# A change to a kernel

A Trainium2 kernel in raw Bass. Each change is traced through the code before it is run; then its result is given, and at the end why.

## The inputs

From the reference program:

~~~python
kernel_name = 'mk_xattn_ffn_d1_seqx_r4_6fd75a'
~~~

The reference program's inputs, by name, type and shape:

~~~text
x: float32 [1, 2048, 256]
ctx_1024: float32 [1, 1601, 256]
mask_BxS2_bk0: bool [1, 1601]
L0_xattn_ln_x_g: float32 [256]
L0_xattn_ln_x_b: float32 [256]
L0_xattn_ln_l_g: float32 [256]
L0_xattn_ln_l_b: float32 [256]
L0_xattn_q_gamma: float32 [64]
L0_xattn_k_gamma: float32 [64]
L0_xattn_W_q: float32 [256, 256]
L0_xattn_W_kv: float32 [256, 512]
L0_xattn_W_out: float32 [256, 256]
L0_xattn_b_out: float32 [256]
L0_ffn_w1: float32 [1024, 256]
L0_ffn_conv_w: float32 [1024, 1, 3]
L0_ffn_conv_b: float32 [1024]
L0_ffn_w2: float32 [256, 1024]
~~~

## The kernel

This version passes the check below. Parts that the changes do not touch are left out, as marked.

~~~python
from contextlib import ExitStack
import numpy as np
import concourse.bass as bass
from concourse import mybir
ALU = mybir.AluOpType
ACT = mybir.ActivationFunctionType
AX = mybir.AxisListType
F32 = mybir.dt.float32
F16 = mybir.dt.float16
BF16 = mybir.dt.bfloat16
I32 = mybir.dt.int32
U8 = mybir.dt.uint8
P = 128
# ... lines 14 to 25 left out
class Chain:
    def __init__(self, engine, sem, before=0, passed=None):
        self.engine, self.sem, self.before, self.n, self.passed = engine, sem, before, 0, passed
    def __call__(self, instruction):
# ... lines 30 to 32 left out
        if self.passed is not None:
            self.engine.sem_inc(self.passed, 1)
# ... lines 35 to 39 left out
):
    S, D = x.shape[1], x.shape[2]
# ... lines 42 to 45 left out
    HID = w1.shape[0]
    T = S // P
    KD = D // P
    J = HID // P
# ... lines 50 to 64 left out
    FB = 4 * P
    NF = S // FB
    FT = FB // P
# ... lines 68 to 72 left out
    with es:
# ... lines 74 to 77 left out
        sc = [es.enter_context(nc.psum_tensor(f"sc{i}", [P, 2, 512], F32)) for i in range(2)]
        heads = es.enter_context(nc.psum_tensor("heads", [P, 2, 512], F32))
        bx = es.enter_context(nc.psum_tensor("bx", [P, 512], F32))
        by = es.enter_context(nc.psum_tensor("by", [P, 512], F32))
        bank = [sc[0][:, 0, :], sc[0][:, 1, :], sc[1][:, 0, :], sc[1][:, 1, :], heads[:, 0, :], heads[:, 1, :], bx[:, :], by[:, :]]
        xs = sb("xs", [P, NT, D], F32)
# ... lines 84 to 95 left out
        wout = sb("wout", [P, KD, D], F32)
        w1t = sb("w1t", [P, KD, HID], F16)
        w2t = sb("w2t", [P, J, D], F16)
# ... lines 99 to 101 left out
        wout16 = sb("wout16", [P, 2, KD, D], F16)
# ... lines 103 to 105 left out
        cw = sb("cw", [P, J, 3], F32)
        cb = sb("cb", [P, J], F32)
# ... lines 108 to 123 left out
        fu = sb("fu", [P, 4, FT], F32)
        edges = sb("edges", [P, J, 2], F32)
        shifts = sb("shifts", [P, 4], F32)
# ... lines 127 to 133 left out
        z = view(2 * D).rearrange("p (t d) -> p t d", t=2)
# ... lines 135 to 146 left out
        sizes = arena[:, xd0 + 5 * P * 4:xd0 + 5 * P * 4 + HID * D // P // 2]
        y = view(2 * D).rearrange("p (t d) -> p t d", t=2)
        dq16 = view(2 * D).bitcast(F16).rearrange("p (e t d) -> p e t d", e=2, t=2)
        lnrow = cbuf[0:4 * KD, 0:P]
        ot = cbuf[:, 2 * D:4 * D].rearrange("p (t k c) -> p t k c", t=2, k=KD)
        ot16 = cbuf[:, 2 * D:4 * D].bitcast(F16).rearrange("p (w n) -> p w n", w=2)
        probf = prob[:, :, :, :].rearrange("p k e c -> p (k e c)")
        y_late = [y, probf[:, 0:2 * D].rearrange("p (t d) -> p t d", t=2)]
        dq_late = [dq16, probf[:, 2 * D:4 * D].bitcast(F16).rearrange("p (e t d) -> p e t d", e=2, t=2)]
        ot_late = [ot, probf[:, 4 * D:6 * D].rearrange("p (t k c) -> p t k c", t=2, k=KD)]
        qst = dq16[:, 0, :, 0:P]
        kqs = prob[:, 0, 0, :].bitcast(F16).rearrange("p (e c) -> p e c", e=2)
        mqs = prob[:, 0, 1, :]
        mrow = strip[:, :]
        shrow = strip[:, :].bitcast(F16).rearrange("p (h c) -> p h c", h=H)
        w1raw = xs[:, T + J:T + 2 * J, :].rearrange("p j d -> p (j d)")
        w2raw = cbuf[:, 0:KD * HID]
        wlow = [raw_.bitcast(F16) for raw_ in (w1raw, w2raw)]
        kkf = kk[:, :, :, :, :].rearrange("p g t e c -> p (g t e c)").bitcast(F32)
        vf = vs[:, :].bitcast(F32)
        ct = [f[:, n * J * FB:(n + 1) * J * FB].rearrange("p (j c) -> p j c", j=J) for f, n in ((kkf, 0), (kkf, 1), (vf, 0))]
        qf = qq[:, :, :, :].rearrange("p e g s -> p (e g s)").bitcast(F32)
        uf = [qf[:, n * HID:(n + 1) * HID] for n in range(2)]
        uq = [qf[:, 2 * HID + n * HID // 2:2 * HID + (n + 1) * HID // 2].bitcast(F16) for n in range(2)]
        ores = [cbuf[:, (2 + n) * BT * D:(3 + n) * BT * D].rearrange("p (t d) -> p t d", t=BT) for n in range(2)]
        probh = arena[:, 0:QUAD * 2 * CHUNK].bitcast(BF16).rearrange("p (k e c two) -> p k e c two", k=QUAD, e=2, two=2)[:, :, :, :, 1]
        names = """ln_in ln_ps ln_ready w_norm w_rest w_values w_proj mask_in row_zero w_ffn pairs_in ident_ready consts zero_ready count_step
            count_ready scale_ready limit_ready max_ps max_step max_taken qst_ready kq_ready shift_col shift_ps
            shift_ready kb_ready col_in stats_step rstd_step rstd_ready z_ready zt_ready
            lnt_ready v_ps proj_ready raw_ready vhi_ready vlo_ready sq_ready ss_ready rms_ready qkn_ready
            qkt_ready kh_ready kl_ready qh_ready ql_ready wabs_ready wsum_ps wmean_step
# ... lines 178 to 184 stand in the diff
        scores_ready = [sem(f"scores_ready{j}") for j in range(QUAD)]
        exp_done = [sem(f"exp_done{j}") for j in range(QUAD)]
        rest_ready = [sem(f"rest_ready{j}") for j in range(QUAD)]
        k_staged = [sem(f"k_staged{i}") for i in range(2)]
        q_staged = [sem(f"q_staged{i}") for i in range(HP)]
        late_step = [sem(f"late_step{i}") for i in range(2)]
        late_normed = [sem(f"late_normed{i}") for i in range(2)]
        late_inverse = [sem(f"late_inverse{i}") for i in range(2)]
        late_rounded = [sem(f"late_rounded{i}") for i in range(2)]
        stored = [sem(f"stored{i}") for i in range(2)]
        block = es.enter_context(nc.Block())
        pq = bank[0].rearrange("p (g t c) -> p g t c", g=HP, t=2)
        zt = bank[1].rearrange("p (k t c) -> p k t c", k=KD, t=2)
        pqk = [[bank[2], bank[3]], [bank[6], bank[7]]]
        pv = bank[4].rearrange("p (t h d) -> p t h d", t=2, h=H)
        pk = bank[5].rearrange("p (t g c) -> p t g c", t=2, g=HP)
        pk_late = [bank[7].rearrange("p (t g c) -> p t g c", t=2, g=HP), bank[6].rearrange("p (t g c) -> p t g c", t=2, g=HP)]
        hb = [bank[2], bank[3], bank[6]]
# ... lines 203 to 219 stand in the diff
            return s["uq_ready"], m + 1 - sum(k < m for k in by_dve)
        def turned_before(n, t):
            m = n * FT + t
            if n < NF - 1:
                return m - 2
            return (-1, m - 3, m - 3, m - 3)[t]
        BY_POOL = (NF - 1) * FT - 1
        def steps_before(m):
            return m + max(0, m - BY_POOL)
        def wait(engine, name, value):
            if not isinstance(value, int) or value > 0:
                engine.wait_ge(s[name] if isinstance(name, str) else name, value)
        def quads_of(engine):
            engine.wait_ge(s["count_ready"], 1)
            return engine.value_load(counti[64:65, 0:1], min_val=1, max_val=CP // 2) + XP // 2
        def unsafe(engine):
            engine.wait_ge(s["limit_ready"], 1)
            return engine.value_load(counti[64:65, 1:2], min_val=0, max_val=1)
        def first_projections(engine, turn, finish, last=None):
            L, C = "latent", "context"
# ... lines 240 to 267 left out
        def _(sp):
# ... lines 269 to 298 left out
            def stage_keys(g, n, i, first=False):
                for pr in range(2):
                    if not first:
                        wait(sp, scores_ready[2 * pr + 1], n)
                        sp.sem_inc(s["passed"], 1)
# ... lines 304 to 313 left out
            def load_weights():
                sp.dma_start(w1raw.rearrange("p (j d) -> p j d", j=J), w1.rearrange("(j p) d -> p j d", p=P)).then_inc(s["w_ffn"], 16)
# ... lines 316 to 322 left out
            with sp.If(nq > XP // 2 + 1):
                sp.wait_ge(s["ss_ready"], nq * 4)
                sp.sem_inc(s["passed"], 1)
# ... lines 326 to 329 left out
            sp.sem_inc(s["passed"], 1)
# ... lines 331 to 350 left out
            for n in range(NB - 1):
                sp.wait_ge(s["res_ready"], n * BT + BT)
                sp.dma_start(outt[:, n * BT:(n + 1) * BT, :], ores[n % 2]).then_inc(stored[n % 2], 16)
            for t in range(BT):
                sp.wait_ge(s["res_ready"], (NB - 1) * BT + t + 1)
# ... lines 356 to 359 left out
        def _(pool):
# ... lines 361 to 370 left out
            g.memset(shifts[:, 0:1], ROUND_HALF).then_inc(s["consts"], 1)
            g.memset(shifts[:, 1:2], -HALF_AT).then_inc(s["consts"], 1)
            g.memset(shifts[:, 2:3], ROUND).then_inc(s["consts"], 1)
            g.memset(shifts[:, 3:4], -1.0).then_inc(s["consts"], 1)
            pool.wait_ge(s["consts"], 7)
            def norm_scale(n, kind):
                wait(pool, "stats_step", 4 * n + 4)
                wait(pool, "z_ready", n)
                pool.sem_inc(s["passed"], 1)
# ... lines 380 to 384 left out
                pool.sem_inc(s["passed"], 1)
# ... lines 386 to 391 left out
            def bias_to_rows(n):
                row = b_out.rearrange("(a t d) -> a t d", a=1, t=1)
                pool.wait_ge(s["z_ready"], n + 1)
                pool.dma_start(xs[:, 2 * n:2 * n + 2, :], row.to_broadcast([P, 2, D]), accum_op=ALU.add).then_inc(s["bias_in"], 16)
# ... lines 396 to 404 left out
            def prep_scale(b, cols=slice(0, 2)):
                pool.wait_ge(s["prep_step"], 4 * b + 4)
                pool.sem_inc(s["passed"], 1)
                step = Chain(pool, s["rstd2_step"], b, s["passed"])
                step(g.tensor_scalar(frs[:, 0, cols], fmv[:, cols, 1], LN_EPS, None, ALU.add))
                g.tensor_tensor(frs[:, 1, cols], frs[:, 0, cols], halves[:, 0:2], ALU.pow).then_inc(s["rstd2_ready"], 1)
            def inverse_scale(m, t):
                pool.wait_ge(s["scale_step"], steps_before(m) + 1)
                g.tensor_scalar(fu[:, 1, t:t + 1], fu[:, 0, t:t + 1], QUANT_EPS, 1.0 / 127.0, ALU.max, ALU.mult).then_inc(s["scale_pool"], 1)
                pool.wait_ge(s["scale_pool"], m + 1)
                g.tensor_tensor(fu[:, 2, t:t + 1], fu[:, 1, t:t + 1], shifts[:, 3:4], ALU.pow).then_inc(s["uscale_ready"], 1)
            def scale_back(n, t):
                m = n * FT + t
                if m < BY_POOL:
                    inverse_scale(m, t)
                else:
                    pool.wait_ge(s["scale_step"], steps_before(m) + 2)
                wait(pool, "res_ready", m - FT + 1)
                g.tensor_tensor(fu[:, 3, t:t + 1], fu[:, 1, t:t + 1], wmean[:, 1:2], ALU.mult).then_inc(s["scale_back"], 1)
# ... lines 424 to 437 left out
            for n in range(NF):
                for t in range(FT):
                    scale_back(n, t)
        @block.vector
        def _(dve):
# ... lines 443 to 474 left out
            def stats(n):
                if isinstance(n, int):
                    dve.wait_ge((d_x + d_c)[n], 16)
                elif not isinstance(n, int) and n.max_val < XP:
# ... lines 479 to 481 left out
                dve.sem_inc(s["passed"], 1)
                for t in range(2):
                    e.bn_stats(st[:, t, :], token_tile(n, t)).then_inc(s["stats_step"], 1)
                for t in range(2):
                    dve.wait_ge(s["stats_step"], n * 4 + 2)
                    dve.sem_inc(s["passed"], 1)
# ... lines 488 to 557 left out
            def settle(value):
                if not isinstance(value, int):
                    dve.sem_inc(s["passed"], 1)
# ... lines 561 to 575 left out
            def weights_mean():
# ... lines 577 to 579 left out
                step(e.tensor_scalar(wmean[:, 0:2], wmean[:, 2:4], 1.0 / (HID * D), QUANT_EPS, ALU.mult, ALU.max))
# ... lines 581 to 626 left out
            def row_normed(b):
# ... lines 628 to 631 left out
                last.then_inc(s["row_step"], 1)
            def row_largest(b):
                dve.wait_ge(s["row_step"], 7 * b + 1)
                e.tensor_reduce(fq[:, 0, 0:2], y, AX.X, ALU.max, apply_absolute_value=True).then_inc(s["row_step"], 1)
            def row_scale(b):
                dve.wait_ge(s["row_step"], 7 * b + 2)
                e.tensor_scalar(fq[:, 1, 0:2], fq[:, 0, 0:2], QUANT_EPS, 1.0 / 127.0, ALU.max, ALU.mult).then_inc(s["row_step"], 1)
            def row_inverse(b):
                dve.wait_ge(s["row_step"], 7 * b + 3)
                e.reciprocal(fq[:, 2, 0:2], fq[:, 1, 0:2]).then_inc(s["row_step"], 1)
            def row_rounded(b):
                dve.wait_ge(s["row_step"], 7 * b + 4)
# ... lines 644 to 646 left out
                last.then_inc(s["row_step"], 1)
            def row_scaled_back(b):
                dve.wait_ge(s["row_step"], 7 * b + 5)
# ... lines 650 to 652 left out
                last.then_inc(s["row_step"], 1)
            def row_high(b):
                dve.wait_ge(s["row_step"], 7 * b + 6)
                wait(dve, "xd_ps", b)
                e.tensor_copy(dq16[:, 0, :, :], y).then_inc(s["row_step"], 1)
            def row_low(b):
                dve.wait_ge(s["row_step"], 7 * b + 7)
                e.tensor_tensor(dq16[:, 1, :, :], y, dq16[:, 0, :, :], ALU.subtract).then_inc(s["dq_ready"], 1)
# ... lines 661 to 698 left out
            def first_two_units(nq):
# ... lines 700 to 716 left out
                e.memset(xd[:, :, :, S + 1:S + 2], 0.0).then_inc(s["pad_done"], 1)
# ... lines 718 to 732 left out
            def left_tap(n, j):
                dve.wait_ge(s["center_ready"], n * J + j + 1)
                c = ct[n % 3][:, j, 1:FB]
                e.scalar_tensor_tensor(out=c, in0=hb[(n * J + j) % 3][:, 0:FB - 1], scalar=cw[:, j, 0:1], in1=c,
                                       op0=ALU.mult, op1=ALU.add).then_inc(s["left_ready"], 1)
            def right_tap(n, j):
                dve.wait_ge(s["left_ready"], n * J + j + 1)
                c = ct[n % 3][:, j, 0:FB - 1]
                e.scalar_tensor_tensor(out=c, in0=hb[(n * J + j) % 3][:, 1:FB], scalar=cw[:, j, 2:3], in1=c,
                                       op0=ALU.mult, op1=ALU.add).then_inc(s["taps_done"], 1)
            def edge_products(n):
                dve.wait_ge(s["edge_ps"], n + 1)
                e.tensor_tensor(edges[:, :, :], edge_bank(n), cw[:, :, 0:3:2], ALU.mult).then_inc(s["edge_step"], 1)
            def edge_taps(n, k):
                js = slice(2 * k, 2 * k + 2)
                dve.wait_ge(s["edge_step"], n + 1)
                dve.wait_ge(s["taps_done"], n * J + 2 * k + 2)
                c = ct[n % 3][:, js, 0:FB:FB - 1]
                e.tensor_tensor(c, c, edges[:, js, :], ALU.add).then_inc(s["edge_done"], 1)
            def largest(n, t):
                m = n * FT + t
                dve.wait_ge(s["ut_ps"], m + 1)
                e.tensor_reduce(fu[:, 0, t:t + 1], ut[turned(n, t)], AX.X, ALU.max, apply_absolute_value=True).then_inc(s["scale_step"], 1)
# ... lines 756 to 761 stand in the diff
            def result(n, t):
                m = n * FT + t
                dve.wait_ge(s["scale_back"], m + 1)
                dve.wait_ge(s["o_ps"], m + 1)
                wait(dve, stored[m // BT % 2], m // BT // 2 * 16)
                e.scalar_tensor_tensor(out=ores[m // BT % 2][:, m % BT, :], in0=product_bank(n, t), scalar=fu[:, 3, t:t + 1], in1=xs[:, m, :],
                                       op0=ALU.mult, op1=ALU.add).then_inc(s["res_ready"], 1)
            def whole(n, t):
                m = n * FT + t
                dve.wait_ge(s["uqt_ps"], m + 1)
                dve.wait_ge(s["o_ps"], m - 1)
                e.tensor_scalar(uq[t % 2], uqt[turned(n, t)], -HALF_AT, None, ALU.add).then_inc(taken(m)[0], 1)
            def late_shift(i):
                b = NB - 2 + i
                dve.wait_ge(s["rstd2_ready"], b + 1)
                cols = slice(2 * i, 2 * i + 2)
                e.scalar_tensor_tensor(out=fq[:, 1, cols], in0=fmv[:, cols, 0], scalar=-1.0, in1=frs[:, 1, cols], op0=ALU.mult, op1=ALU.mult).then_inc(late_step[i], 1)
            def late_largest(i):
                dve.wait_ge(late_normed[i], 1)
                e.tensor_reduce(fq[:, 0, 2 * i:2 * i + 2], y_late[i], AX.X, ALU.max, apply_absolute_value=True).then_inc(late_step[i], 1)
# ... lines 782 to 799 left out
            def feed_forward():
# ... lines 801 to 843 left out
                for n in range(1, NF):
                    left_tap(n, 0)
                    right_tap(n, 0)
                    if n > 1:
                        result(n - 2, 2)
                    left_tap(n, 1)
                    right_tap(n, 1)
                    largest(n - 1, 0)
# ... lines 852 to 854 left out
                    right_tap(n, 2)
                    left_tap(n, 3)
                    largest(n - 1, 1)
                    right_tap(n, 3)
                    left_tap(n, 4)
                    if n > 1:
                        result(n - 2, 3)
                    right_tap(n, 4)
                    edge_taps(n, 1)
                    left_tap(n, 5)
                    largest(n - 1, 2)
                    right_tap(n, 5)
                    left_tap(n, 6)
                    left_tap(n, 7)
                    right_tap(n, 6)
                    edge_taps(n, 2)
                    right_tap(n, 7)
                    result(n - 1, 0)
                    edge_taps(n, 3)
                    largest(n - 1, 3)
# ... lines 875 to 887 stand in the diff
            with dve.If(quads + look < XP // 2 + 2):
                fixed = XP // 2 + 1
                keys_and_first_quads(fixed)
                first_two_units(fixed)
                for c in range(NCH - 1):
                    for hp in range(HP):
                        unit_with_rows(fixed, c * HP + hp, c, hp)
                feed_forward()
            with dve.Else():
                nq = quads
                projections_left(dve, nq, turn, finish, last_squares)
                with dve.If(look < 1):
                    keys_and_first_quads(nq)
                with dve.Else():
                    last_keys(nq, 0)
                    normed_heads(nq * 2 - 1, H, 1)
                    last_keys(nq, 1)
                    e.memset(mrow[64:65, 0:T * P], SHIFT)
                    e.tensor_scalar(mrow[64:65, T * P:NT * P], mu8[64:65, :], -MASKED, MASKED + SHIFT, ALU.mult, ALU.add)
                    e.memset(y[:, 0, 0:P], 0.0).then_inc(s["max_step"], 1)
                    dve.wait_ge(s["max_step"], 1)
                    for hp in range(HP):
                        with dve.Fori(0, T) as t:
# ... lines 911 to 913 left out
                            for eh in range(2):
                                m = (t + hp * T) * 2 + eh
                                e.memset(largest_score[:, 0:1], -3e38).then_inc(s["max_step"], 1)
                                with dve.Fori(0, nq) as i:
                                    n = nq * m + i
                                    dve.wait_ge(s["max_step"], n + m + 2)
                                    dve.sem_inc(s["passed"], 1)
# ... lines 921 to 925 left out
                                    e.tensor_reduce(largest_score[:, 1:2], bank[0], AX.X, ALU.max).then_inc(s["max_taken"], 1)
# ... lines 927 to 933 left out
                                e.tensor_copy(shrow[0:1, hp * 2 + eh, cols],
                                              bank[1][0:1, 0:P]).then_inc(s["shift_ready"], 1)
# ... lines 936 to 970 left out
        def _(act):
            a_ = nc.scalar
            with nc.allow_non_contiguous_dma(reason="a few hundred numbers, one per partition"):
                for i, (gain, bias) in enumerate(((ln_l_g, ln_l_b), (ln_x_g, ln_x_b))):
                    act.dma_start(lnrow[2 * i * KD:(2 * i + 1) * KD, :], gain.rearrange("(k p) -> k p", p=P)).then_inc(s["ln_in"], 16)
                    act.dma_start(lnrow[(2 * i + 1) * KD:(2 * i + 2) * KD, :], bias.rearrange("(k p) -> k p", p=P)).then_inc(s["ln_in"], 16)
            act.wait_ge(s["consts"], 1)
            a_.activation(largest_score[:, 0:1], halves[:, 0:1], ACT.Exp)
# ... lines 979 to 985 left out
            a_.activation(lng[:, :, :, :].rearrange("p i c k -> p (i c k)"), bank[2][:, 0:4 * KD], ACT.Copy).then_inc(s["ln_ready"], 1)
            act.wait_ge(s["ln_ready"], 1)
            def evacuate(n, g0, par):
                wait(act, "proj_ready", n + 1)
                wait(act, "qkn_ready", n - 1)
                for t in range(2):
                    last = a_.activation(raw[par][:, t, g0:, :], pqk[par][t][:, g0 * DH:].rearrange("p (g d) -> p g d", d=DH), ACT.Copy)
                last.then_inc(s["raw_ready"], 1)
            def gains(n, kind, par):
                wait(act, "zt_ready", n + 1)
                wait(act, "proj_ready", n - 1)
                for k in range(KD):
                    last = a_.activation(lnt[par][:, k, :, :], zt[:, k, :, :], ACT.Identity,
                                         scale=lng[:, kind, 0, k:k + 1], bias=lng[:, kind, 1, k:k + 1])
                last.then_inc(s["lnt_ready"], 1)
            def square(n, g0, par):
                wait(act, "raw_ready", n + 1)
                wait(act, "ss_ready", 2 * n)
                a_.activation(sq[:, :, g0:, :], raw[par][:, :, g0:, :], ACT.Square).then_inc(s["sq_ready"], 1)
            def k_high(n):
                wait(act, "qkt_ready", n + 1)
                a_.activation(kk[:, :, bass.ds(2 * n, 2), 0, :], pk.rearrange("p t g c -> p g t c"), ACT.Copy).then_inc(s["kh_ready"], 1)
            def v_high(n):
                wait(act, "v_ps", n + 1)
                a_.activation(v[:, bass.ds(2 * n, 2), :, 0:DH], pv, ACT.Copy).then_inc(s["vhi_ready"], 1)
            def q_high(n):
                cols = bass.ds(n * 2 * P, 2 * P)
                a_.activation(qh[:, :, cols], pq.rearrange("p g t c -> p g (t c)"),
# ... lines 1014 to 1041 left out
            def settle(value):
                if not isinstance(value, int):
                    act.sem_inc(s["passed"], 1)
# ... lines 1045 to 1051 left out
            def last_high(nq, i):
# ... lines 1053 to 1055 left out
                a_.activation(kk[:, :, bass.ds(2 * n, 2), 0, :], pk_late[i].rearrange("p t g c -> p g t c"), ACT.Copy).then_inc(s["kh_ready"], 1)
            def weights_summed(n):
                act.wait_ge(s["w_ffn"], 32)
                wait(act, "wabs_ready", n)
                half = (w1raw, w2raw)[n // 2][:, n % 2 * (HID * D // P // 2):(n % 2 + 1) * (HID * D // P // 2)]
                a_.activation(sizes, half, ACT.Abs, accum_out=wsum[:, n:n + 1]).then_inc(s["wabs_ready"], 1)
            def weights_rounded(w, half):
                src = (w1raw, w2raw)[w][:, half * (HID * D // P // 2):(half + 1) * (HID * D // P // 2)]
                act.wait_ge(s["wmean_ready"], 2)
                a_.activation(src, src, ACT.Identity, scale=wmean[:, 2 + w:3 + w], bias=shifts[:, 0:1]).then_inc(s["wround_ready"], 1)
            def weights_t(w, half):
                act.wait_ge(s["wt_ps"], w + 1)
                dst = w1t[:, half, :] if w == 0 else w2t[:, half * 4:(half + 1) * 4, :].rearrange("p j d -> p (j d)")
                a_.activation(dst, (bx if half == 0 else by)[:, :].bitcast(F16), ACT.Identity, bias=shifts[:, 1:2]).then_inc(s["wt_ready"], 1)
            def exponential(n, i, j):
                act.wait_ge(scores_ready[j], n + 1)
                settle(n)
                a_.activation(prob[:, j, :, :], sc[(j + 1) % 2][:, :, :], ACT.Exp, bias=kb[:, bass.ds(i * QUAD + j, 1)]).then_inc(exp_done[j], 1)
# ... lines 1074 to 1076 left out
            def heads_high(b):
                act.wait_ge(s["ot_ps"], b + 1)
                a_.activation(ot16[:, 0, :], rows_bank(b)[0], ACT.Copy).then_inc(s["ot_high"], 1)
            def rows_t(b):
                act.wait_ge(s["xd_ps"], b + 1)
                for t in range(2):
                    last = a_.activation(xd[:, :, :, bass.ds(b * 2 * P + t * P + 1, P)],
# ... lines 1084 to 1128 left out
            def center(n, j):
                act.wait_ge(s["h_ps"], n * J + j + 1)
                if n > 2:
                    act.wait_ge(s["ut_ps"], (n - 2) * FT)
                a_.activation(ct[n % 3][:, j, :], hb[(n * J + j) % 3], ACT.Identity, scale=cw[:, j, 1:2],
                              bias=cb[:, j:j + 1]).then_inc(s["center_ready"], 1)
            def center_ahead(n, j):
                if n + j // J < NF:
                    center(n + j // J, j % J)
            def silu(n, k):
                act.wait_ge(s["edge_done"], n * FT + k + 1)
                c = ct[n % 3][:, 2 * k:2 * k + 2, :]
                a_.activation(c, c, ACT.Silu).then_inc(s["u_ready"], 1)
            def quantize(n, t):
                m = n * FT + t
                if m < BY_POOL:
                    act.wait_ge(s["uscale_ready"], m + 1)
                else:
                    act.wait_ge(s["uscale_late"], m + 1 - BY_POOL)
                wait(act, "uqt_ps", m - 1)
                a_.activation(uf[t % 2], ut[turned(n, t)], ACT.Identity, scale=fu[:, 2, t:t + 1], bias=shifts[:, 0:1]).then_inc(s["uf_ready"], 1)
# ... lines 1150 to 1157 stand in the diff
                a_.activation(ot_late[i].rearrange("p t k c -> p (t k c)"), rows_bank(b)[0], ACT.Copy).then_inc(s["ot_ready"], 1)
            def late_norm(i):
                b = NB - 2 + i
                act.wait_ge(late_step[i], 1)
                for t in range(2):
                    c = 2 * i + t
                    last = a_.activation(y_late[i][:, t, :], xs[:, b * 2 + t, :], ACT.Identity, scale=frs[:, 1, c:c + 1], bias=fq[:, 1, c:c + 1])
                last.then_inc(late_normed[i], 1)
            def late_rounding(i):
                act.wait_ge(late_inverse[i], 1)
                for t in range(2):
                    last = a_.activation(y_late[i][:, t, :], y_late[i][:, t, :], ACT.Identity, scale=fq[:, 2, 2 * i + t:2 * i + t + 1], bias=shifts[:, 2:3])
                last.then_inc(late_rounded[i], 1)
            def feed_forward():
                center(0, 0)
                center(0, 1)
                center(0, 2)
                center(0, 3)
                late_heads_t(0)
                late_heads_t(1)
                a_.activation(largest_score[:, 0:1], halves[:, 0:1], ACT.Silu)
# ... lines 1179 to 1195 left out
                for n in range(1, NF):
# ... lines 1197 to 1200 left out
                    whole(n - 1, 0)
                    center_ahead(n, 5)
                    quantize(n - 1, 1)
                    silu(n, 1)
                    center_ahead(n, 6)
                    center_ahead(n, 7)
                    whole(n - 1, 1)
                    quantize(n - 1, 2)
                    silu(n, 2)
                    center_ahead(n, 8)
                    if n < NF - 1:
                        whole(n - 1, 2)
                    silu(n, 3)
                    center_ahead(n, 9)
                    if n < NF - 1:
                        quantize(n - 1, 3)
                    center_ahead(n, 10)
                    if n < NF - 1:
                        whole(n - 1, 3)
                whole(2, 2)
                quantize(2, 3)
# ... lines 1222 to 1228 stand in the diff
            with act.If(quads + look < XP // 2 + 2):
                fixed = XP // 2 + 1
                act.wait_ge(s["kb_ready"], 1)
                exponential(0, 0, 0)
                exponential(0, 0, 1)
                last_high(fixed, 0)
                exponential(0, 0, 2)
                exponential(0, 0, 3)
                exponentials(1, 1)
                last_high(fixed, 1)
                first_two_units(fixed)
                for b in range(HP * (NCH - 1)):
                    unit(fixed, b)
                feed_forward()
            with act.Else():
                nq = quads
                projections_left(act, nq, turn, finish, last_raw)
                last_high(nq, 0)
                act.wait_ge(s["kb_ready"], 1)
                with act.If(look < 1):
# ... lines 1249 to 1261 left out
        def _(pe):
            t_ = nc.tensor
            pe.wait_ge(s["ident_ready"], 3)
            pe.wait_ge(s["consts"], 7)
            def awake(n, b=0):
                for _ in range(n):
                    t_.matmul(bank[b][:, 0:P], ident16[:, :], one16[:, :], start=True, stop=True)
            awake(WAKE // 4)
            pe.wait_ge(s["ln_in"], 16 * 4)
            t_.transpose(bank[2][:, 0:4 * KD], lnrow, ident[0:4 * KD, 0:4 * KD]).then_inc(s["ln_ps"], 1)
            awake(WAKE // 2)
            def transpose_z(n):
                wait(pe, "z_ready", n + 1)
                wait(pe, "lnt_ready", n)
                for k in range(KD):
                    for t in range(2):
                        last = t_.transpose(zt[:, k, t, :], z[:, t, k * P:(k + 1) * P], ident[:, :])
                last.then_inc(s["zt_ready"], 1)
            def project_values(n, par):
# ... lines 1281 to 1286 left out
                for t in range(2):
                    for k in range(KD):
                        last = t_.matmul(pv[:, t, :, :].rearrange("p h d -> p (h d)"), lnt[par][:, k, t, :], wqkv[:, k, 2 * INNER:3 * INNER],
                                         start=(k == 0), stop=(k == KD - 1))
                last.then_inc(s["v_ps"], 1)
            def project(n, kind, par):
# ... lines 1293 to 1297 left out
                for t in range(2):
                    for k in range(KD):
                        last = t_.matmul(pqk[par][t][:, c0:2 * INNER], lnt[par][:, k, t, :], wqkv[:, k, c0:2 * INNER],
                                         start=(k == 0), stop=(k == KD - 1))
                last.then_inc(s["proj_ready"], 1)
            def transpose_qk(n, kind):
# ... lines 1304 to 1307 left out
                for t in range(2):
                    for g in range(HP):
                        last = t_.transpose(pk[:, t, g, :], qkn[:, t, H + 2 * g:H + 2 * g + 2, :].rearrange("p e d -> p (e d)"), ident[:, :])
                    if kind == "latent":
                        for g in range(HP):
                            last = t_.transpose(pq[:, g, t, :], qkn[:, t, 2 * g:2 * g + 2, :].rearrange("p e d -> p (e d)"), ident[:, :])
# ... lines 1314 to 1325 left out
            def weights_total():
                pe.wait_ge(s["wabs_ready"], 4)
                t_.matmul(bx[:, 0:4], ones[:, :], wsum[:, :], start=True, stop=True).then_inc(s["wsum_ps"], 1)
            def transpose_weights(w):
# ... lines 1330 to 1332 left out
                for j in range(J):
                    for k in range(KD):
                        if w == 0:
                            half, col, src = k, j, j * D + k * P
# ... lines 1337 to 1339 left out
                        last = t_.transpose(dst, wlow[w][:, 2 * src:2 * (src + P):2], ident16[:, :])
                last.then_inc(s["wt_ps"], 1)
            vt = vs[:, :].rearrange("p (t n) -> p t n", n=VW)
            def transpose_heads(b):
                pe.wait_ge(s["heads_done"], (b // HP + 1) * HP)
                wait(pe, "xd_ready", b)
                for t in range(2):
                    for k in range(KD):
                        last = t_.transpose(rows_bank(b)[0][:, (t * KD + k) * P:(t * KD + k + 1) * P], att[:, b * 2 + t, k * P:(k + 1) * P], ident[:, :])
                last.then_inc(s["ot_ps"], 1)
            def out_project(b):
                pe.wait_ge(s["ot_ready"], b + 1)
                wait(pe, "x1_ready", b)
                for t in range(2):
                    n = 0
                    for k in range(KD):
                        at_ = (t * KD + k) * P
                        for h_, w_ in ((0, 0), (0, 1), (1, 0)):
                            last = t_.matmul(rows_bank(b)[1][:, t * D:(t + 1) * D], ot16[:, h_, at_:at_ + P], wout16[:, w_, k, :], start=(n == 0), stop=(n == 5))
                            n += 1
                last.then_inc(s["y_ps"], 1)
            def transpose_rows(b):
                pe.wait_ge(s["dq_ready"], b + 1)
                for t in range(2):
                    for k in range(KD):
                        for w in range(2):
                            at_ = ((t * KD + k) * 2 + w) * P
                            last = t_.transpose(rows_bank(b)[0].bitcast(F16)[:, at_:at_ + P], dq16[:, w, t, k * P:(k + 1) * P], ident16[:, :])
                last.then_inc(s["xd_ps"], 1)
            def path(nq):
                fixed = isinstance(nq, int)
                def settle():
                    if not fixed:
                        pe.sem_inc(s["passed"], 1)
# ... lines 1374 to 1384 left out
                def last_keys(i):
# ... lines 1386 to 1388 left out
                    for t in range(2):
                        for g in range(HP):
                            last = t_.transpose(pk_late[i][:, t, g, :], qkn[:, t, H + 2 * g:H + 2 * g + 2, :].rearrange("p e d -> p (e d)"), ident[:, :])
# ... lines 1392 to 1397 left out
                def largest_scores():
# ... lines 1399 to 1408 left out
                    for hp in range(HP):
                        with pe.Fori(0, T) as t:
                            pe.wait_ge(s["qst_ready"], t + hp * T + 1)
                            settle()
                            for eh in range(2):
                                m = (t + hp * T) * 2 + eh
                                rows = slice(eh * DH, (eh + 1) * DH)
                                with pe.Fori(0, nq) as i:
                                    pe.wait_ge(s["kq_ready"], nq * m + i + 1)
                                    settle()
                                    for n, (q_, k_) in enumerate(((0, 0), (1, 0), (0, 1))):
                                        t_.matmul(bank[0], qst[rows, q_, :], kqs[rows, k_, :], start=(n == 0), stop=False)
                                    t_.matmul(bank[0], ones[64:65, :], mqs[64:65, :], start=False, stop=True).then_inc(s["max_ps"], 1)
                                pe.wait_ge(s["shift_col"], m + 1)
                                t_.transpose(bank[1][:, 0:P], y[:, 0, 0:P], ident[:, :]).then_inc(s["shift_ps"], 1)
                    pe.wait_ge(s["shift_ready"], T * H)
                def score(c, hp, n, j, shifted, begins=False):
# ... lines 1426 to 1433 left out
                    for r, (k_, q_) in enumerate(((0, 0), (0, 1), (1, 0))):
                        for eh in range(2):
                            rows = slice(eh * DH, (eh + 1) * DH)
                            last = t_.matmul(sc[(j + 1) % 2][:, eh, :], kst[rows, j // 2, j % 2, k_, :], qs[rows, hp, q_, :],
                                             start=(r == 0), stop=(r == 2 and not shifted))
                    if shifted:
                        for eh in range(2):
                            last = t_.matmul(sc[(j + 1) % 2][:, eh, :], one16[0:1, :], shrow[0:1, hp * 2 + eh, bass.ds(c * CHUNK, CHUNK)],
                                             start=False, stop=True)
                    last.then_inc(scores_ready[j], 1)
                def values(hp, n, i, j, first, last_tile):
                    pe.wait_ge(rest_ready[j], n + 1)
                    for eh in range(2):
                        row = vt[:, bass.ds(i * (QUAD * H) + j * H + hp * 2 + eh, 1), :].rearrange("p a n -> p (a n)")
                        for sub in range(SUB):
# ... lines 1449 to 1451 left out
                            t_.matmul(o, hi, row[:, 0:OW], start=first and sub == 0, stop=False, skip_group_check=True)
                            t_.matmul(o[:, 0:DH], hi, row[:, OW:VW], start=False, stop=False, skip_group_check=True)
                            mm = t_.matmul(o, lo, row[:, 0:OW], start=False, stop=last_tile, skip_group_check=True)
# ... lines 1455 to 1520 left out
            def hidden(n, j):
                m = n * J + j
                pe.wait_ge(s["xd_ready"], min(NB - 2, 2 * n + 2) if n < NF - 1 else NB)
                wait(pe, "taps_done", m - 2)
                q = 0
                for k in range(KD):
                    for w in range(2):
                        last = t_.matmul(hb[m % 3], w1t[:, k, j * P:(j + 1) * P], xd[:, k, w, n * FB + 1:n * FB + 1 + FB],
# ... lines 1529 to 1531 left out
            def hidden_ahead(n, j):
                if n + j // J < NF:
                    hidden(n + j // J, j % J)
            def hidden_edges(n):
# ... lines 1536 to 1538 left out
                elif n > 1:
                    pe.wait_ge(s["uf_ready"], (n - 1) * FT)
                for j in range(J):
                    q = 0
                    for k in range(KD):
                        for w in range(2):
                            last = t_.matmul(edge_bank(n)[:, j, :], w1t[:, k, j * P:(j + 1) * P], xd[:, k, w, n * FB:n * FB + FB + 2:FB + 1],
                                             start=(q == 0), stop=(q == 3))
                            q += 1
                last.then_inc(s["edge_ps"], 1)
            def tokens_first(n, t):
                m = n * FT + t
                if m < 2:
                    pe.wait_ge(s["x1_ready"], NB - 1 + m)
                    pe.wait_ge(s["xd_ready"], NB - 1 + m)
                if t == 1 and n < NF - 1:
                    pe.wait_ge(s["edge_step"], n + 2)
                pe.wait_ge(s["u_ready"], n * FT + FT)
                if turned_before(n, t) >= 0:
                    pe.wait_ge(*taken(turned_before(n, t)))
                for j in range(J):
                    last = t_.transpose(ut[turned(n, t)][:, j * P:(j + 1) * P], ct[n % 3][:, j, t * P:(t + 1) * P], ident[:, :])
                last.then_inc(s["ut_ps"], 1)
            def hidden_first(n, t):
                m = n * FT + t
                pe.wait_ge(s["uf_ready"], m + 1)
                for j in range(J):
                    last = t_.transpose(uqt[turned(n, t)][:, j * P:(j + 1) * P], uf[t % 2].bitcast(F16)[:, 2 * j * P:2 * (j + 1) * P:2], ident16[:, :])
                last.then_inc(s["uqt_ps"], 1)
# ... lines 1568 to 1578 stand in the diff
                pe.wait_ge(s["heads_done"], NCH * HP)
                for t in range(2):
                    for k in range(KD):
                        last = t_.transpose(rows_bank(b)[0][:, (t * KD + k) * P:(t * KD + k + 1) * P], att[:, b * 2 + t, k * P:(k + 1) * P], ident[:, :])
                last.then_inc(s["ot_ps"], 1)
            def late_project(i):
                b = NB - 2 + i
                pe.wait_ge(s["ot_ready"], b + 1)
                for t in range(2):
                    for k in range(KD):
                        last = t_.matmul(rows_bank(b)[1][:, t * D:(t + 1) * D], ot_late[i][:, t, k, :], wout[:, k, :], start=(k == 0), stop=(k == KD - 1))
                last.then_inc(s["y_ps"], 1)
            def late_rows_first(i):
                b = NB - 2 + i
                pe.wait_ge(s["dq_ready"], b + 1)
                for t in range(2):
                    for k in range(KD):
                        for w in range(2):
                            at_ = ((t * KD + k) * 2 + w) * P
                            last = t_.transpose(rows_bank(b)[0].bitcast(F16)[:, at_:at_ + P], dq_late[i][:, w, t, k * P:(k + 1) * P], ident16[:, :])
                last.then_inc(s["xd_ps"], 1)
            def feed_forward():
                pe.wait_ge(s["xd_ready"], NB - 2)
                pe.wait_ge(s["pad_done"], 1)
# ... lines 1603 to 1625 left out
                for n in range(1, NF):
                    tokens_first(n - 1, 0)
                    hidden_ahead(n, 3)
                    if n > 1:
                        hidden_first(n - 2, 3)
                    if n > 1:
                        hidden_edges(n)
                    hidden_ahead(n, 4)
                    tokens_first(n - 1, 1)
                    if n > 1:
                        second_product(n - 2, 3)
                    hidden_first(n - 1, 0)
                    hidden_ahead(n, 5)
                    hidden_ahead(n, 6)
                    tokens_first(n - 1, 2)
                    hidden_ahead(n, 7)
                    hidden_first(n - 1, 1)
                    second_product(n - 1, 0)
                    hidden_ahead(n, 8)
                    tokens_first(n - 1, 3)
                    hidden_ahead(n, 9)
                    hidden_first(n - 1, 2)
                    second_product(n - 1, 1)
                    hidden_ahead(n, 10)
# ... lines 1650 to 1667 stand in the diff
                path(XP // 2 + 1)[1](False)
                feed_forward()
            with pe.Else():
                largest_scores, attention = path(quads)
                with pe.If(find_largest < 1):
                    attention(False)
                    feed_forward()
                with pe.Else():
                    largest_scores()
                    attention(True)
                    feed_forward()
_INS = ["x", "ctx_1024", "mask_BxS2_bk0", "L0_xattn_ln_x_g", "L0_xattn_ln_x_b", "L0_xattn_ln_l_g",
        "L0_xattn_ln_l_b", "L0_xattn_q_gamma", "L0_xattn_k_gamma", "L0_xattn_W_q", "L0_xattn_W_kv",
        "L0_xattn_W_out", "L0_xattn_b_out", "L0_ffn_w1", "L0_ffn_conv_w", "L0_ffn_conv_b", "L0_ffn_w2"]
def kernel(**inputs):
    import numpy as np
    import concourse.bacc as bacc
    from concourse.bass_utils import run_bass_kernel_spmd
    nc = bacc.Bacc("TRN2", target_bir_lowering=False, num_devices=1)
    arrays, args = {}, []
# ... lines 1688 to 1696 left out
~~~

## The check

Each version is built for the chip and then run in the instruction-level simulator with its race detector on. The run must end, and the outputs must be finite and agree with the reference within bounds. A version can fail by a data race, a semaphore race, a deadlock, NaN or inf, wrong values, a read of memory that it has not written, or a refusal by the build. The simulator fills memory that was never written with NaN and refuses most reads of bytes that still belong to an earlier tile.

## Change 1, to the kernel above

~~~diff
--- before.py
+++ after.py
@@ -178,7 +178,7 @@
             wmean_ready wround_ready wq_ready wt_ps wt_ready out_ready rec_step
             heads_done ot_ps ot_high ot_ready y_ps wout_step wout_ready bias_in x1_ready prep_step rstd2_step
             rstd2_ready dq_ready xd_ps xd_ready h_ps edge_ps center_ready left_ready taps_done edge_step edge_done
-            u_ready row_step ut_ps scale_step scale_pool scale_back uscale_ready uscale_late uf_ready uqt_ps uq_ready uq_late0 uq_late1 o_ps res_ready pad_done passed""".split()
+            u_ready row_step ut_ps scale_step scale_pool scale_back uscale_ready uscale_late uf_ready uqt_ps uq_ready uq_late0 uq_late1 uq_late2 o_ps res_ready pad_done passed""".split()
         s = {n: sem(n) for n in names}
         d_x = [sem(f"x_in{i}") for i in range(XP)]
         d_c = [sem(f"c_in{i}") for i in range(CFULL + 1)]
@@ -203,17 +203,20 @@
         ut = [b[:, :, :].rearrange("p b c -> p (b c)") for b in (sc[0], heads, sc[1])]
         uqt = [t[:, 0:512].bitcast(F16) for t in ut]
         ob = [bank[7][:, 0:D], bank[6][:, 0:D]]
+        SPREAD = NF * FT - FT - 2
         def edge_bank(n):
             b = bank[7][:, D:D + 2 * J] if n == 0 else bank[5][:, 0:2 * J]
             return b.rearrange("p (j e) -> p j e", e=2)
         def product_bank(n, t):
-            return ob[t % 2 if n == NF - 1 else 0]
+            return ob[max(0, n * FT + t - SPREAD) % 2]
         row_banks = [(bx[:, :], by[:, :]), (bank[0], bank[1]), (bank[4], bank[5])]
         def rows_bank(b):
             return row_banks[max(0, b - NB + 3) if isinstance(b, int) else 0]
         def turned(n, t):
             return (n * FT + t) % 2 if n < NF - 1 else (2, 0, 1, 2)[t]
-        by_dve = [(NF - 2) * FT + 3, (NF - 1) * FT + 2]
+        by_dve = [(NF - 2) * FT + 3, (NF - 1) * FT + 1, (NF - 1) * FT + 2]
+        def whole_of(m):
+            return dq16[:, :, :, :].rearrange("p w t d -> p (w t d)") if m == NF * FT - 1 else uq[m % 2]
         def taken(m):
             if m in by_dve:
                 return s[f"uq_late{by_dve.index(m)}"], 1
@@ -756,6 +759,7 @@
                 if m < BY_POOL:
                     return
                 dve.wait_ge(s["scale_step"], steps_before(m) + 1)
+                dve.wait_ge(s["scale_back"], m - FT + 1)
                 e.tensor_scalar(fu[:, 1, t:t + 1], fu[:, 0, t:t + 1], QUANT_EPS, 1.0 / 127.0, ALU.max, ALU.mult).then_inc(s["scale_step"], 1)
                 dve.wait_ge(s["scale_step"], steps_before(m) + 2)
                 e.reciprocal(fu[:, 2, t:t + 1], fu[:, 1, t:t + 1]).then_inc(s["uscale_late"], 1)
@@ -875,13 +879,14 @@
                     result(n - 1, 1)
                 largest(3, 0)
                 whole(2, 3)
+                largest(3, 1)
                 result(2, 2)
-                largest(3, 1)
                 largest(3, 2)
+                largest(3, 3)
+                whole(3, 1)
                 result(2, 3)
-                largest(3, 3)
+                whole(3, 2)
                 result(3, 0)
-                whole(3, 2)
                 result(3, 1)
                 result(3, 2)
                 result(3, 3)
@@ -1150,8 +1155,9 @@
             def whole(n, t):
                 m = n * FT + t
                 act.wait_ge(s["uqt_ps"], m + 1)
-                wait(act, "o_ps", m - 1)
-                a_.activation(uq[t % 2], uqt[turned(n, t)], ACT.Identity, bias=shifts[:, 1:2]).then_inc(s["uq_ready"], 1)
+                if m < NF * FT - 1:
+                    wait(act, "o_ps", m - 1)
+                a_.activation(whole_of(m), uqt[turned(n, t)], ACT.Identity, bias=shifts[:, 1:2]).then_inc(s["uq_ready"], 1)
             def late_heads_t(i):
                 b = NB - 2 + i
                 act.wait_ge(s["ot_ps"], b + 1)
@@ -1222,7 +1228,6 @@
                 quantize(3, 0)
                 whole(3, 0)
                 quantize(3, 1)
-                whole(3, 1)
                 quantize(3, 2)
                 quantize(3, 3)
                 whole(3, 3)
@@ -1568,11 +1573,14 @@
             def second_product(n, t):
                 m = n * FT + t
                 pe.wait_ge(*taken(m))
-                wait(pe, "res_ready", m - (n == NF - 1 and t > 0))
+                if m <= SPREAD:
+                    wait(pe, "res_ready", m)
+                elif m >= SPREAD + 2:
+                    pe.wait_ge(s["res_ready"], m - 1)
                 if m == 0:
                     pe.wait_ge(s["edge_step"], 1)
                 for j in range(J):
-                    last = t_.matmul(product_bank(n, t), uq[t % 2][:, j * P:(j + 1) * P], w2t[:, j, :], start=(j == 0), stop=(j == J - 1))
+                    last = t_.matmul(product_bank(n, t), whole_of(m)[:, j * P:(j + 1) * P], w2t[:, j, :], start=(j == 0), stop=(j == J - 1))
                 last.then_inc(s["o_ps"], 1)
             def late_heads_first(i):
                 b = NB - 2 + i
@@ -1650,18 +1658,18 @@
                     if n < NF - 1:
                         second_product(n - 1, 2)
                 tokens_first(3, 0)
+                tokens_first(3, 1)
+                hidden_first(2, 3)
                 second_product(2, 2)
-                hidden_first(2, 3)
-                tokens_first(3, 1)
+                tokens_first(3, 2)
                 hidden_first(3, 0)
-                tokens_first(3, 2)
                 second_product(2, 3)
                 tokens_first(3, 3)
                 hidden_first(3, 1)
                 second_product(3, 0)
-                second_product(3, 1)
                 hidden_first(3, 2)
                 hidden_first(3, 3)
+                second_product(3, 1)
                 second_product(3, 2)
                 second_product(3, 3)
             with pe.If(quads + find_largest < XP // 2 + 2):
~~~

### Trace

1. The hunks in order.
 - (a) A new semaphore name, `uq_late2`.
 - (b) `SPREAD`, `product_bank`, `by_dve` gaining one entry, and a new `whole_of` that returns `dq16` for the last token tile.
 - (c) In DVE `largest`, a new wait on `scale_back` before the write of `fu[:, 1, t]`.
 - (d) The DVE tail reordered, with `whole(3, 1)` added.
 - (e) ACT `whole`: destination `whole_of(m)`, and no `o_ps` wait for the last m.
 - (f) The ACT tail loses `whole(3, 1)`.
 - (g) `second_product` gets new `res_ready` waits and the operand `whole_of(m)`.
 - (h) The PE tail reordered.

2. Constants. The tail calls of index 3 and the loops to `NF` give NF = 4. `FB = 4 * P` gives FT = 4. `edge_taps` with pairs k = 0..3 gives J = 8, so HID = 1024. `weights_t` copies 1024 fp16 values of one bank into `w2t[:, half * 4:(half + 1) * 4, :]`, so D = 256 and KD = 2. Then SPREAD = 16 - 4 - 2 = 10, `by_dve` = [11, 13, 14] and BY_POOL = 11.

3. Do the `taken` counts agree with the increments? DVE `whole` runs for m = 11, 13 and 14, and increments `taken(m)[0]`, which is `uq_late0`, `uq_late1` and `uq_late2`, once each. All three names now exist. ACT `whole` runs for 0..10, 12 and 15, which is 13 increments. `taken(10)` asks for 11, `taken(12)` for 13 - 1 = 12, `taken(15)` for 16 - 3 = 13. Each semaphore has one incrementing engine and the counts match.

4. Product banks. For m ≤ 10 `max(0, ...)` gives `ob[0]` (bank 7); 11 gives bank 6, 12 bank 7, 13 bank 6, 14 bank 7, 15 bank 6. Reuse waits: m = 12 asks `res_ready` 11, so result 10 has left bank 7; 13 asks 12 (result 11); 14 asks 13; 15 asks 14. These are exact.

5. m = 11 has no `res_ready` wait: who else holds bank 6? It is `hb[2]`, last written by hidden index 29, that is (3, 5), since 29 % 3 = 2. Its readers are `center(3, 5)` and the two taps. `second_product(2, 3)` waits on `uq_late0`, incremented by DVE `whole(2, 3)`, which follows `edge_taps(3, 3)`. That one waits `taps_done` ≥ 24 + 8 = 32, so all taps are complete, and `left_tap` waited on `center_ready`. The Trainium skill makes two engines on one bank and quadrant a collision, even at different addresses; here bank 6 has no remaining reader, and result 10 reads bank 7. The suspicion closes at `dve.wait_ge(s["taps_done"], n * J + 2 * k + 2)`.

6. The new destination `dq16`. `view(2 * D).bitcast(F16)` holds 1024 fp16 values, so `p (w t d)` is contiguous and equals the 1024 values of `uqt` and the eight 128-column slices of the matmul. The arena's layout lines are left out. What is printed: `dq16` is used with `xd` and `y` live, and its last earlier reader is `late_rows_first(0)` on PE. ACT writes it after `uqt_ps` ≥ 16, from a far later PE transpose; the Trainium skill says PE matmuls start and complete in program order, so that read is over. The late writes into `dq16` precede `dq_ready`. In the tail the live operands are in `kk`, `vs`, `qq`, `cbuf`, `xs` and `fu`, none of them this view. The dropped `o_ps` wait guarded `uq[1]`, which m = 15 no longer writes.

7. The `uq` buffers. DVE m = 13 writes `uq[1]` after `o_ps` ≥ 12, so product 11 has read it. DVE m = 14 writes `uq[0]` after `o_ps` ≥ 13, so product 12 has read what ACT wrote. ACT m = 12 waits `o_ps` ≥ 11, so product 10 has read. All three are ordered.

8. `fu` hazards under the new DVE order.
 - Row 1: Pool `scale_back(m - 4)` reads the same column; the new wait `m - FT + 1` covers index m - 4. For m = 15 that is 12, index 11.
 - Row 0: m = 13 overwrites what Pool read for 9, after result 9 in the loop; m = 14 comes after `result(2, 2)`; column 3 for m = 15 was last read by DVE itself, with `scale_step` waited for.
 - Row 2: for m = 15 ACT `quantize(2, 3)` read it. DVE `whole(2, 3)` waited `uqt_ps` ≥ 12, which PE reaches only after `uf_ready` 12, so that read is over.
 - For m = 12, 13 and 14 results 8, 9 and 10 precede.

9. `scale_step` counts. steps_before(11) = 11, so its steps reach 12 and 13; steps_before(12) = 13 gives 14 and 15; m = 15 ends at 21. The `largest` calls stay ascending, so the counts hold. `uscale_late` reaches 5 and `quantize(3, 3)` asks 16 - 11 = 5.

10. Deadlock, run by hand through the tail.
 - PE `tokens_first(3, 0)` needs `u_ready` 16, from the loops.
 - `tokens_first(3, 1)` needs `taken(10)`, ACT `whole(2, 2)`, which needs `uqt_ps` 11 and `o_ps` 9, both reached in the PE loop.
 - `hidden_first(2, 3)` needs `uf_ready` 12, from `quantize(2, 3)`, from DVE `largest(2, 3)`, whose new wait is `scale_back` 8; Pool index 7 needs `res_ready` 4.
 - `second_product(2, 2)` needs `res_ready` 10, results 0..9, in the loop.
 - DVE: `largest(3, 0)`, `whole(2, 3)` (`uqt_ps` 12), `largest(3, 1)` (`ut_ps` 14), `result(2, 2)` (`o_ps` 11). All are supplied.
 - PE `tokens_first(3, 2)` on `uq_late0`, `hidden_first(3, 0)`, `second_product(2, 3)`.
 - `tokens_first(3, 3)` on `taken(12)`: ACT `whole(3, 0)` needs `uqt_ps` 13 and `o_ps` 11. Supplied.
 - DVE `largest(3, 3)` needs `ut_ps` 16 and `scale_back` 12: Pool index 11 needs `scale_step` 13 and `res_ready` 8. Supplied.

11. The rest of the chain. `hidden_first(3, 1)` gives `uqt_ps` 14; `second_product(3, 0)` needs `res_ready` 11, result 10, already issued. ACT `quantize(3, 2)` and `(3, 3)` need `uqt_ps` 13 and 14. DVE `whole(3, 1)` needs 14 and `o_ps` 12; `result(2, 3)` needs `scale_back` 12; `whole(3, 2)` needs `uqt_ps` 15 and `o_ps` 13, both before `second_product(3, 1)` on PE. That product needs `uq_late1` and `res_ready` 12. Results 12 and 13 then release products 14 and 15. No cycle.

12. Turned buffers. m = 13 uses buffer 0 after 10, m = 14 buffer 1 after 11, m = 15 buffer 2 after 12; the waits name these. Buffer 2 first covers banks 2 and 3, `hb[0]` and `hb[1]`, whose taps are over by `u_ready` 16. Bank 5, the edge bank, was released earlier by `edge_step` 4 in `tokens_first(2, 1)`.

13. Operand rules. DVE and ACT read `uqt` from PSUM as fp16, where the Trainium skill allows any dtype for reads, and write SBUF. Matmul operands remain fp16 in SBUF.

14. Weighing. No fault was found. The riskiest new access is the ACT write into `dq16`, closed on printed lines by `act.wait_ge(s["uqt_ps"], m + 1)`, with the arena's layout unseen; next is bank 6 for m = 11, closed by the `taps_done` wait. The forecast is a pass.

Verdict before the run: it passes the check (chance of passing: 88 in 100).

### Result

The version passed the check. It also gave the right result on a Trainium2 chip.

## Why change 1 passed

A near version failed with a data race:

~~~text
PsumBankConflict: PSUM bank conflict (core 0): PE WRITE(by) and the earlier DVE READ(by) both use PSUM bank 7, partitions 0-31, and nothing orders them: the earlier instruction is DVE instruction #586 and engine PE is only synchronized with DVE instructions through #582.
[cut]
~~~

From that version to this one (the hunks that bear on the fault; 3 others are left out):

~~~diff
--- before.py
+++ after.py
@@ -203,5 +203,5 @@
         ut = [b[:, :, :].rearrange("p b c -> p (b c)") for b in (sc[0], heads, sc[1])]
         uqt = [t[:, 0:512].bitcast(F16) for t in ut]
-        ob = [bank[7][:, 0:D], bank[6][:, 0:D], bank[7][:, D:2 * D], bank[6][:, D:2 * D]]
+        ob = [bank[7][:, 0:D], bank[6][:, 0:D]]
         SPREAD = NF * FT - FT - 2
         def edge_bank(n):
@@ -209,5 +209,5 @@
             return b.rearrange("p (j e) -> p j e", e=2)
         def product_bank(n, t):
-            return ob[max(0, n * FT + t - SPREAD) % 4]
+            return ob[max(0, n * FT + t - SPREAD) % 2]
         row_banks = [(bx[:, :], by[:, :]), (bank[0], bank[1]), (bank[4], bank[5])]
         def rows_bank(b):
@@ -879,6 +881,6 @@
                 whole(2, 3)
                 largest(3, 1)
+                result(2, 2)
                 largest(3, 2)
-                result(2, 2)
                 largest(3, 3)
                 whole(3, 1)
@@ -1573,10 +1576,10 @@
                 if m <= SPREAD:
                     wait(pe, "res_ready", m)
-                elif m >= SPREAD + 4:
-                    pe.wait_ge(s["res_ready"], m - 3)
+                elif m >= SPREAD + 2:
+                    pe.wait_ge(s["res_ready"], m - 1)
                 if m == 0:
                     pe.wait_ge(s["edge_step"], 1)
                 for j in range(J):
-                    last = t_.matmul(product_bank(n, t), uq[t % 2][:, j * P:(j + 1) * P], w2t[:, j, :], start=(j == 0), stop=(j == J - 1))
+                    last = t_.matmul(product_bank(n, t), whole_of(m)[:, j * P:(j + 1) * P], w2t[:, j, :], start=(j == 0), stop=(j == J - 1))
                 last.then_inc(s["o_ps"], 1)
             def late_heads_first(i):
~~~

The riskiest place is PSUM banks 6 and 7, where PE writes a new product while DVE may still be reading an older one. Here `ob` has one slot per bank, and `pe.wait_ge(s["res_ready"], m - 1)` for m ≥ 12 holds each product until the result two back has been read: 12 waits for result 10, 13 for 11, 14 for 12, 15 for 13. Product 11 goes to bank 6 while result 10 reads bank 7.

The near version had four half-bank slots and, past m = 10, waited on `res_ready` only for m ≥ 14. Product 12 took `bank[7][:, D:2 * D]` with no `res_ready` wait, while result 10 read the low half of bank 7. Different columns, same bank: the Trainium skill's PSUM page says two engines collide by bank and quadrant, not by address, and the message applies that rule.

The message does not name the pair; it is likely `result(2, 2)` against `second_product(3, 0)`. If compute instructions are numbered, the near order puts `result(2, 2)` four after the reciprocal of `largest(3, 1)`, which `hidden_first(3, 1)` reaches through `uf_ready`: #582 and #586. The near version was not run on a chip, as far as shown.

The trace in hindsight. The forecast was right. Step 4 decided it, with product 12 asking for 11 results, and step 5 closed bank 6 for product 11. One false step: step 6 says "the live operands are in `kk`, `vs`, `qq`, `cbuf`, `xs` and `fu`"; `w2t`, `wmean` and `shifts` are live too, since `second_product` reads `w2t` and `whole` reads `shifts`. `w2t` is its own tensor, and the conclusion stands. Step 6 also rested on the left-out arena lines. The pass settles that doubt for the simulator, and the run on the chip gave the right result. The counts in steps 3, 7, 8, 9, 10 and 11 recount correctly.

To carry over. When matmul outputs are moved among PSUM slots, check each write against reads of the whole bank and quadrant, not of the columns: a slot in the other half of a bank still needs the wait for the reader.
